# A change to a kernel

A Trainium2 kernel in raw Bass. Each change is traced through the code before it is run; then its result is given, and at the end why.

## The inputs

From the reference program:

~~~python
kernel_name = 'mk_adj_resnorm_d2_adj_r2_0b7c56'
~~~

The reference program's inputs, by name, type and shape:

~~~text
x: float32 [64, 128, 128]
adj: int32 [64, 128, 128]
nodemask: float32 [64, 128]
L0_gnn_W_fwd: float32 [128, 128]
L0_gnn_W_bwd: float32 [128, 128]
L0_gnn_W_loop: float32 [128, 128]
L0_gnn_Wg_fwd: float32 [128, 128]
L0_gnn_Wg_bwd: float32 [128, 128]
L0_gnn_Wg_loop: float32 [128, 128]
L0_gnn_b_fwd: float32 [39, 128]
L0_gnn_b_bwd: float32 [39, 128]
L0_gnn_b_loop: float32 [1, 128]
L0_gnn_bg_fwd: float32 [39, 128]
L0_gnn_bg_bwd: float32 [39, 128]
L0_gnn_bg_loop: float32 [1, 128]
L1_gnn_W: float32 [128, 128]
L1_gnn_a: float32 [256]
~~~

## The kernel

This version passes the check below. Parts that the changes do not touch are left out, as marked.

~~~python
import concourse.bass as bass
from concourse import mybir
from contextlib import ExitStack
F32 = mybir.dt.float32
BF16 = mybir.dt.bfloat16
I32 = mybir.dt.int32
ALU = mybir.AluOpType
ACT = mybir.ActivationFunctionType
X_AXIS = mybir.AxisListType.X
B, N, D = 64, 128, 128
G = 4
GROUPS = B // G
RING = 4
AGES = 5
RELATIONS = 39
EPS = 1e-5
SLOPE = 0.2
MASKED = -2.0 ** 126
FLOOR = -1e30
TINY = 1e-30
PARTS = 3
TERMS = PARTS * G * 2
class Group:
    def __init__(self, quad, offset, live=True):
        self.quad, self.offset, self.live = quad, offset, live
        self.slot = offset % RING
        self.half = offset % 2
        self.done = RING * quad + offset + 1
        self.loads = 16 * (quad + offset // RING + 1)
        self.stores = 16 * (2 * quad + offset // 2 + 2)
    def back(self, n):
        return Group(self.quad, self.offset - n)
def steps(engine, quad0, body):
    def step(quad, j, k):
        groups = []
        for age in range(AGES):
            live = k is None or 0 <= k - age < GROUPS
            groups.append(Group(quad, j - age, live))
        body(*groups)
    for k in range(RING):
        step(quad0, k, k)
    with engine.Fori(quad0 + 1, quad0 + GROUPS // RING) as quad:
        for j in range(RING):
            step(quad, j, None)
    for j in range(AGES - 1):
        step(quad0 + GROUPS // RING, j, GROUPS + j)
def wait_reuse(engine, semaphore, count):
    if not isinstance(count, int) or count > 0:
        engine.wait_ge(semaphore, count)
def gnn_kernel(nc, x_both, adj, w_loop, wT_loop, wgT_loop, b_loop, bg_loop, w_dir, wT_dir, wgT_dir, rel_bias,
               w_att, wT_att, a_att, identity, selectors, out):
    extra_dram = nc.dram_tensor("relation_messages", [N, B, D], F32, kind="Internal").ap()
    ctx = ExitStack()
    with ctx:
        def sb(name, shape, dt=F32):
            return ctx.enter_context(nc.sbuf_tensor(name, shape, dt))
        def sem(name):
            return ctx.enter_context(nc.semaphore(name))
        x_sb = sb("x_sb", [128, RING, 2, G, 128])
        adj_sb = sb("adj_sb", [N, RING, G, N], I32)
        extra_sb = sb("extra_sb", [N, RING, G, D])
        gate_sb = sb("gate_sb", [N, 2, G, D])
# ... lines 63 to 66 left out
        y_sb = sb("y_sb", [N, 2, G, D])
        stats1 = sb("stats1", [N, 2, G, 6])
        mv1 = sb("mv1", [N, 2, G, 2])
        norm1 = sb("norm1", [N, 2, 4, G])
        x1_sb = sb("x1_sb", [N, RING, G, D])
        x1T_sb = sb("x1T_sb", [D, 2, G, N])
        wh_sb = sb("wh_sb", [N, RING, G, D + 2])
        parts_sb = sb("parts_sb", [N, 2, PARTS, G, 2], BF16)
        rest_sb = sb("rest_sb", [N, 2, G, 2])
        rows_sb = sb("rows_sb", [TERMS, 2, N], BF16)
        slope_sb = sb("slope_sb", [N, 2, G, N])
        logit_sb = sb("logit_sb", [N, 2, G, N])
        rowmax = sb("rowmax", [N, 2, G])
        negmax = sb("negmax", [N, 2, G])
        e_sb = sb("e_sb", [N, 2, G, N])
        rowsum = sb("rowsum", [N, 2, G])
        safesum = sb("safesum", [N, 2, G])
        rinv = sb("rinv", [N, 2, G])
        eT_sb = sb("eT_sb", [N, 2, G, N])
        z_sb = sb("z_sb", [N, 2, G, D])
        stats2 = sb("stats2", [N, 2, G, 6])
        mv2 = sb("mv2", [N, 2, G, 2])
        norm2 = sb("norm2", [N, 2, 3, G])
# ... lines 90 to 95 left out
        ident = sb("ident", [128, 128])
# ... lines 97 to 105 left out
        neg_half = sb("neg_half", [N, G])
        eps_sb = sb("eps_sb", [N, G])
# ... lines 108 to 111 left out
        w1u = sb("w1u", [D, D + 2])
        a_sb = sb("a_sb", [D, 2])
# ... lines 114 to 133 left out
        def bank(name, free=(512,), dt=F32):
            return ctx.enter_context(nc.psum_tensor(name, [128, *free], dt))
        ps_t0 = bank("ps_t0", (G, 128))
        ps_t1 = bank("ps_t1", (G, 128))
        ps_hg = [bank(f"ps_hg{i}", (2, 256)) for i in range(2)]
# ... lines 139 to 141 left out
        ps_m = bank("ps_m", (G, 128))
        wh_ps = [t[:, 0:2 * (D + 2)].rearrange("p (b d) -> p b d", b=2) for t in (ps_w0, ps_w1)]
        rows_ps = ps_w0[0:TERMS, 384:448].bitcast(BF16)
# ... lines 145 to 148 left out
        s_stored = [sem(f"stored{i}") for i in range(2)]
        s_w0, s_w1 = sem("loop_weights_in"), sem("loop_biases_in")
        s_w2, s_w3 = sem("attention_weights_in"), sem("identity_in")
        names = ("hg_ready0 hg_ready1 gate_ready0 gate_ready1 vals_ready one_ready zero_ready over_ready total_ready "
                 "o_ready sum_ready y_ready stats1_ready mv1_ready negmean1_ready var1_ready rstd1_ready shift1_ready "
                 "x1_ready x1T_ready x1T_copied wh_ready0 wh_ready1 wh_copied hi_ready rest_ready mid_ready parts_ready "
                 "rows_ready rows_copied logit_ready slope_ready lrelu_ready rowmax_ready negmax_ready e_ready eT_ready "
                 "eT_copied m_ready safesum_ready rinv_ready z_ready stats2_ready mv2_ready negmean2_ready var2_ready "
                 "rstd2_ready out_ready")
        s = {name: sem(name) for name in names.split()}
        s_const = sem("constants_ready")
        s_setup_pe = sem("setup_products")
        s_setup_dve = sem("setup_copies")
# ... lines 162 to 165 left out
        REL_PE = RELATIONS + 5
        REL_DVE = 4 * RELATIONS + 4
        SETUP_COPIES = 10
        block = ctx.enter_context(nc.Block())
        @block.sync
        def _(sp):
            QUADS = GROUPS // RING
# ... lines 173 to 185 left out
            def store(g, first):
                at = RING * (g.quad - first) + g.offset
                sp.wait_ge(s["out_ready"], g.done)
                sp.dma_start(out[:, bass.ds(at * G, G), :], out_sb[:, g.half]).then_inc(s_stored[g.half], 16)
# ... lines 190 to 236 left out
        def _(pe):
            pe.wait_ge(s_w0, 48)
            nc.tensor.matmul(ps_o[:, 0, :], w_sb[:, :], wgT_sb[:, :], start=True, stop=True).then_inc(s_setup_pe, 1)
            pe.wait_ge(s_w2, 48)
            nc.tensor.matmul(ps_m[:, 0, 0:2], watt_sb[:, :], a_sb[:, :], start=True, stop=True)\
                .then_inc(s_setup_pe, 1)
            pe.wait_ge(s_const, 4)
            pe.wait_ge(s_setup_dve, SETUP_COPIES)
            pe.wait_ge(s_w3, 32)
            def h_g(a, p):
                nc.tensor.matmul(ps_hg[p][:, :, :], ones_bf[0:96, :], bias_bf[0:96, :, :], start=True, stop=False)
                for i in range(2):
                    last = nc.tensor.matmul(ps_hg[p][:, i, :], x_sb[:, a.slot, 1, 2 * p + i, :], whg[:, :],
                                            start=False, stop=(i == 1))
                last.then_inc(s[f"hg_ready{p}"], 1)
            def body(a, b, c, d, e):
                if b.live:
                    pe.wait_ge(s["one_ready"], b.done)
                    pe.wait_ge(s["vals_ready"], b.done)
                    wait_reuse(pe, s["y_ready"], c.done)
                    for i in range(G):
                        last = nc.tensor.matmul(ps_o[:, i, :], one_sb[:, b.half, i, :], vals_sb[:, b.half, i, :],
                                                start=True, stop=True)
                    last.then_inc(s["o_ready"], 1)
                if c.live:
                    pe.wait_ge(s["x1T_copied"], c.done)
                    wait_reuse(pe, s["rows_copied"], d.done)
                    for p in range(2):
                        if p == 1:
                            wait_reuse(pe, s["lrelu_ready"], d.done)
                        for i in range(2):
                            last = nc.tensor.matmul(wh_ps[p][:, i, :], x1T_sb[:, c.half, 2 * p + i, :], w1u[:, :],
                                                    start=True, stop=True)
                        last.then_inc(s[f"wh_ready{p}"], 1)
                if a.live:
                    pe.wait_ge(s_x[a.slot], a.loads)
                    wait_reuse(pe, s["vals_ready"], b.done)
                    h_g(a, 0)
                    h_g(a, 1)
                if c.live:
                    pe.wait_ge(s["parts_ready"], c.done)
                    pe.wait_ge(s["wh_copied"], c.done)
                    nc.tensor.transpose(rows_ps, parts_sb[:, c.half].rearrange("n p b t -> n (p b t)"),
                                        ident_bf[:, :]).then_inc(s["rows_ready"], 1)
                if d.live:
                    pe.wait_ge(s["e_ready"], d.done)
                    wait_reuse(pe, s["eT_copied"], e.done)
                    for i in range(G):
                        last = nc.tensor.transpose(ps_t1[:, i, :], e_sb[:, d.half, i, :], ident[:, :])
                    last.then_inc(s["eT_ready"], 1)
                if c.live:
                    pe.wait_ge(s["zero_ready"], c.done)
                    pe.wait_ge(s["rows_copied"], c.done)
                    nc.tensor.matmul(logit_ps, masked_ident[:, :], zero_sb[:, c.slot], start=True, stop=False)
                    nc.tensor.matmul(logit_ps, rows_sb[:, c.half, :], sel[:, 0], start=False, stop=False)
                    for i in range(G):
                        last = nc.tensor.matmul(logit_ps[:, i, :], sel[:, 1, i, :], rows_sb[:, c.half, :],
                                                start=False, stop=(i == G - 1))
                    last.then_inc(s["logit_ready"], 1)
                if d.live:
                    pe.wait_ge(s["eT_copied"], d.done)
                    wait_reuse(pe, s["z_ready"], e.done)
                    for i in range(G):
                        last = nc.tensor.matmul(ps_m[:, i, :], eT_sb[:, d.half, i, :], wh_sb[:, d.slot, i, 0:D],
                                                start=True, stop=True)
                    last.then_inc(s["m_ready"], 1)
                if b.live:
                    pe.wait_ge(s["x1_ready"], b.done)
                    wait_reuse(pe, s["x1T_copied"], c.done)
                    for i in range(G):
                        last = nc.tensor.transpose(ps_t0[:, i, :], x1_sb[:, b.slot, i, :], ident[:, :])
                    last.then_inc(s["x1T_ready"], 1)
            steps(pe, 0, body)
            pe.wait_ge(s_flag, 2)
            pe.wait_ge(s["x1T_copied"], GROUPS)
# ... lines 312 to 340 left out
        def _(act):
            act.dma_start(wgT_sb[:, :], wgT_loop).then_inc(s_w0, 16)
            act.dma_start(bias_in[:, 0:D], b_loop.broadcast_to([128, D])).then_inc(s_w1, 16)
            act.dma_start(bias_in[:, D:2 * D], bg_loop.broadcast_to([128, D])).then_inc(s_w1, 16)
            act.dma_start(watt_sb[:, :], w_att).then_inc(s_w2, 16)
            act.dma_start(w1u[:, 0:D], wT_att).then_inc(s_w2, 16)
            act.dma_start(a_sb[:, :], a_att).then_inc(s_w2, 16)
            act.dma_start(ident[:, :], identity).then_inc(s_w3, 16)
            act.dma_start(sel_f[:, :, :, :], selectors.rearrange("r (c b n) -> r c b n", c=2, b=G)).then_inc(s_w3, 16)
            act.wait_ge(s_const, 4)
            def body(a, b, c, d, e):
                if a.live:
                    act.wait_ge(s_adj[a.slot], a.loads)
                    wait_reuse(act, s["total_ready"], c.done)
                    nc.scalar.activation(adj_over[:, a.half], adj_sb[:, a.slot], ACT.Relu, bias=neg_one[:, :],
                                         accum_out=adj_sum[:, a.half:a.half + 1]).then_inc(s["over_ready"], 1)
                if c.live:
                    for p in range(2):
                        act.wait_ge(s[f"wh_ready{p}"], c.done)
                        last = nc.scalar.copy(wh_sb[:, c.slot, 2 * p:2 * p + 2, :], wh_ps[p])
                    last.then_inc(s["wh_copied"], 1)
                if d.live:
                    act.wait_ge(s["negmax_ready"], d.done)
                    for i in range(G):
                        last = nc.scalar.activation(e_sb[:, d.half, i, :], logit_sb[:, d.half, i, :], ACT.Exp,
                                                    bias=negmax[:, d.half, i:i + 1],
                                                    accum_out=rowsum[:, d.half, i:i + 1])
                    last.then_inc(s["e_ready"], 1)
                if a.live:
                    wait_reuse(act, s["vals_ready"], c.done)
                    for p in range(2):
                        act.wait_ge(s[f"hg_ready{p}"], a.done)
                        nc.scalar.activation(gate_sb[:, a.half, 2 * p:2 * p + 2, :], ps_hg[p][:, :, D:2 * D],
                                             ACT.Tanh, scale=0.5).then_inc(s[f"gate_ready{p}"], 1)
                if c.live:
                    act.wait_ge(s["rows_ready"], c.done)
                    wait_reuse(act, s["logit_ready"], e.done)
                    nc.scalar.copy(rows_sb[:, c.half, :], rows_ps).then_inc(s["rows_copied"], 1)
                if d.live:
                    act.wait_ge(s["eT_ready"], d.done)
                    nc.scalar.copy(eT_sb[:, d.half], ps_t1[:, :, :]).then_inc(s["eT_copied"], 1)
                if b.live:
                    act.wait_ge(s["shift1_ready"], b.done)
                    for i in range(G):
                        last = nc.scalar.activation(x1_sb[:, b.slot, i, :], y_sb[:, b.half, i, :], ACT.Identity,
                                                    bias=norm1[:, b.half, 3, i:i + 1],
                                                    scale=norm1[:, b.half, 2, i:i + 1])
                    last.then_inc(s["x1_ready"], 1)
                if c.live:
                    act.wait_ge(s["logit_ready"], c.done)
                    wait_reuse(act, s["lrelu_ready"], e.done)
                    nc.scalar.mul(slope_sb[:, c.half], logit_ps, SLOPE).then_inc(s["slope_ready"], 1)
                if b.live:
                    act.wait_ge(s["x1T_ready"], b.done)
                    wait_reuse(act, s["wh_ready1"], b.back(2).done)
                    nc.scalar.copy(x1T_sb[:, b.half], ps_t0[:, :, :]).then_inc(s["x1T_copied"], 1)
# ... lines 397 to 407 left out
        def _(dve):
# ... lines 409 to 436 left out
            nc.vector.tensor_copy(sel[:, :, :, :], sel_f[:, :, :, :]).then_inc(s_setup_dve, 1)
            dve.wait_ge(s_setup_pe, 2)
            nc.vector.tensor_copy(w1u[:, D:D + 2], ps_m[:, 0, 0:2]).then_inc(s_setup_dve, 1)
            def values(a, p):
                dve.wait_ge(s[f"gate_ready{p}"], a.done)
                return nc.vector.scalar_tensor_tensor(
                    vals_sb[:, a.half, 2 * p:2 * p + 2, :], gate_sb[:, a.half, 2 * p:2 * p + 2, :], 1.0,
                    ps_hg[p][:, :, 0:D], ALU.add, ALU.mult)
            def body(a, b, c, d, e, extra=False):
                if b.live:
                    dve.wait_ge(s["o_ready"], b.done)
                    wait_reuse(dve, s["x1_ready"], b.back(2).done)
                    messages = ps_o[:, :, :]
# ... lines 450 to 455 left out
                    nc.vector.scalar_tensor_tensor(y_sb[:, b.half], messages, 0.0, x_sb[:, b.slot, 0], ALU.max, ALU.add)\
                        .then_inc(s["y_ready"], 1)
                    dve.wait_ge(s["y_ready"], b.done)
                    for i in range(G):
                        last = nc.vector.bn_stats(stats1[:, b.half, i, :], y_sb[:, b.half, i, :])
                    last.then_inc(s["stats1_ready"], 1)
                if a.live:
                    dve.wait_ge(s_adj[a.slot], a.loads)
# ... lines 464 to 466 left out
                if b.live:
                    dve.wait_ge(s_const, 4)
                    dve.wait_ge(s["stats1_ready"], b.done)
                    for i in range(G):
                        last = nc.vector.bn_aggr(mv1[:, b.half, i, :], stats1[:, b.half, i, :])
                    last.then_inc(s["mv1_ready"], 1)
                if e.live:
                    dve.wait_ge(s["z_ready"], e.done)
                    for i in range(G):
                        last = nc.vector.bn_stats(stats2[:, e.half, i, :], z_sb[:, e.half, i, :])
                    last.then_inc(s["stats2_ready"], 1)
                if a.live:
                    values(a, 0)
                    wait_reuse(dve, s["logit_ready"], a.back(RING).done)
                    nc.vector.tensor_scalar(zero_sb[:, a.slot], adj_sb[:, a.slot], 0, None, ALU.is_equal)\
                        .then_inc(s["zero_ready"], 1)
                if e.live:
                    dve.wait_ge(s_const, 4)
                    dve.wait_ge(s["stats2_ready"], e.done)
                    for i in range(G):
                        last = nc.vector.bn_aggr(mv2[:, e.half, i, :], stats2[:, e.half, i, :])
                    last.then_inc(s["mv2_ready"], 1)
                if a.live:
                    values(a, 1).then_inc(s["vals_ready"], 1)
                if d.live:
                    dve.wait_ge(s["e_ready"], d.done)
                    nc.vector.tensor_scalar(safesum[:, d.half, :], rowsum[:, d.half, :], TINY, None, ALU.max)\
                        .then_inc(s["safesum_ready"], 1)
# ... lines 495 to 499 left out
                if d.live:
                    dve.wait_ge(s["safesum_ready"], d.done)
                    nc.vector.reciprocal(rinv[:, d.half, :], safesum[:, d.half, :]).then_inc(s["rinv_ready"], 1)
                if c.live:
# ... lines 504 to 506 left out
                if d.live:
                    dve.wait_ge(s["rinv_ready"], d.done)
                    dve.wait_ge(s["m_ready"], d.done)
                    if not c.live:
                        dve.wait_ge(s["out_ready"], d.back(2).done)
                    for i in range(G):
                        last = nc.vector.scalar_tensor_tensor(z_sb[:, d.half, i, :], ps_m[:, i, :],
                                                              rinv[:, d.half, i:i + 1], x1_sb[:, d.slot, i, :],
                                                              ALU.mult, ALU.add)
                        if i == 0 and c.live:
                            dve.wait_ge(s["rowmax_ready"], c.done)
                            nc.vector.tensor_scalar(negmax[:, c.half, :], rowmax[:, c.half, :], FLOOR, -1.0,
                                                    ALU.max, ALU.mult).then_inc(s["negmax_ready"], 1)
                    last.then_inc(s["z_ready"], 1)
                elif c.live:
# ... lines 522 to 524 left out
            steps(dve, 0, body)
# ... lines 526 to 562 left out
                def body_extra(a, b, c, d, e):
                    body(a, b, c, d, e, extra=True)
                steps(dve, GROUPS // RING, body_extra)
        @block.gpsimd
        def _(pool):
            nc.gpsimd.memset(neg_half[:, :], -0.5)
            nc.gpsimd.memset(zero_cols[:, :, :], 0.0)
            nc.gpsimd.memset(adj_total[:, :], 0.0)
            nc.gpsimd.memset(eps_sb[:, :], EPS).then_inc(s_const, 1)
            pool.wait_ge(s_const, 4)
            def scale(g, n, mv, norm):
                pool.wait_ge(s[f"mv{n}_ready"], g.done)
                nc.gpsimd.tensor_tensor(norm[:, g.half, 1, :], mv[:, g.half, :, 1], eps_sb[:, :], ALU.add)\
                    .then_inc(s[f"var{n}_ready"], 1)
                nc.gpsimd.tensor_scalar(norm[:, g.half, 0, :], mv[:, g.half, :, 0], -1.0, 1.0, ALU.mult, ALU.mult)\
                    .then_inc(s[f"negmean{n}_ready"], 1)
                pool.wait_ge(s[f"var{n}_ready"], g.done)
                nc.gpsimd.tensor_tensor(norm[:, g.half, 2, :], norm[:, g.half, 1, :], neg_half[:, :], ALU.pow)\
                    .then_inc(s[f"rstd{n}_ready"], 1)
            def body(a, b, c, d, e):
                if c.live:
                    e_cols = wh_sb[:, c.slot, :, D:D + 2]
                    pool.wait_ge(s["wh_copied"], c.done)
                    wait_reuse(pool, s["rows_ready"], e.done)
                    nc.gpsimd.tensor_tensor(parts_sb[:, c.half, 0], e_cols, zero_cols[:, :, :], ALU.add)\
                        .then_inc(s["hi_ready"], 1)
                    pool.wait_ge(s["hi_ready"], c.done)
                    nc.gpsimd.tensor_tensor(rest_sb[:, c.half], e_cols, parts_sb[:, c.half, 0], ALU.subtract)\
                        .then_inc(s["rest_ready"], 1)
                    pool.wait_ge(s["rest_ready"], c.done)
                    nc.gpsimd.tensor_tensor(parts_sb[:, c.half, 1], rest_sb[:, c.half], zero_cols[:, :, :], ALU.add)\
                        .then_inc(s["mid_ready"], 1)
                    pool.wait_ge(s["mid_ready"], c.done)
                    nc.gpsimd.tensor_tensor(parts_sb[:, c.half, 2], rest_sb[:, c.half], parts_sb[:, c.half, 1],
                                            ALU.subtract).then_inc(s["parts_ready"], 1)
                if b.live:
                    scale(b, 1, mv1, norm1)
                    pool.wait_ge(s["rstd1_ready"], b.done)
                    pool.wait_ge(s["negmean1_ready"], b.done)
                    nc.gpsimd.tensor_tensor(norm1[:, b.half, 3, :], norm1[:, b.half, 2, :], norm1[:, b.half, 0, :],
                                            ALU.mult).then_inc(s["shift1_ready"], 1)
                if a.live:
                    pool.wait_ge(s["over_ready"], a.done)
                    wait_reuse(pool, s["total_ready"], b.done)
                    nc.gpsimd.tensor_tensor(adj_total[:, :], adj_total[:, :], adj_sum[:, a.half:a.half + 1], ALU.add)\
                        .then_inc(s["total_ready"], 1)
                if e.live:
                    pool.wait_ge(s_stored[e.half], e.back(2).stores)
                    scale(e, 2, mv2, norm2)
                    pool.wait_ge(s_const, 4)
                    pool.wait_ge(s["rstd2_ready"], e.done)
                    pool.wait_ge(s["negmean2_ready"], e.done)
                    for i in range(G):
                        last = nc.gpsimd.tensor_scalar(out_sb[:, e.half, i, :], z_sb[:, e.half, i, :],
                                                       norm2[:, e.half, 0, i:i + 1], norm2[:, e.half, 2, i:i + 1],
                                                       ALU.add, ALU.mult)
                    last.then_inc(s["out_ready"], 1)
            steps(pool, 0, body)
            pool.wait_ge(s_flag, 4)
            some = pool.value_load(flag_sb[0:1, 0:1], min_val=0, max_val=N)
            with pool.If(some > 0):
                steps(pool, GROUPS // RING, body)
def kernel(x, adj, nodemask, L0_gnn_W_fwd, L0_gnn_W_bwd, L0_gnn_W_loop, L0_gnn_Wg_fwd, L0_gnn_Wg_bwd,
# ... lines 626 to 630 left out
    selectors = np.zeros((PARTS, G, 2, 2, G, N), np.float32)
    for b in range(G):
        for which in range(2):
# ... lines 634 to 636 left out
    def stacked(fwd, bwd):
        return np.stack([np.asarray(fwd), np.asarray(bwd)], axis=1)
    arrays = {
# ... lines 640 to 648 left out
        "identity": np.eye(128, dtype=np.float32),
# ... lines 650 to 653 left out
    ins = [nc.dram_tensor(name, a.shape, mybir.dt.from_np(a.dtype), kind="ExternalInput").ap()
           for name, a in arrays.items()]
    out = nc.dram_tensor("out", (N, B, D), F32, kind="ExternalOutput").ap()
# ... lines 657 to 660 left out
~~~

## The check

Each version is built for the chip and then run in the instruction-level simulator with its race detector on. The run must end, and the outputs must be finite and agree with the reference within bounds. A version can fail by a data race, a semaphore race, a deadlock, NaN or inf, wrong values, a read of memory that it has not written, or a refusal by the build. The simulator fills memory that was never written with NaN and refuses most reads of bytes that still belong to an earlier tile.

## Change 1, to the kernel above

~~~diff
--- before.py
+++ after.py
@@ -48,7 +48,7 @@
     if not isinstance(count, int) or count > 0:
         engine.wait_ge(semaphore, count)
 def gnn_kernel(nc, x_both, adj, w_loop, wT_loop, wgT_loop, b_loop, bg_loop, w_dir, wT_dir, wgT_dir, rel_bias,
-               w_att, wT_att, a_att, identity, selectors, out):
+               w_att, wT_att, a_att, centre, identity, selectors, out):
     extra_dram = nc.dram_tensor("relation_messages", [N, B, D], F32, kind="Internal").ap()
     ctx = ExitStack()
     with ctx:
@@ -64,12 +64,11 @@
         one_sb = sb("one_sb", [N, 2, G, N])
         zero_sb = sb("zero_sb", [N, RING, G, N], BF16)
         sum_sb = sb("sum_sb", [N, 2, G, D])
-        y_sb = sb("y_sb", [N, 2, G, D])
+        y_sb = sb("y_sb", [N, RING, G, D])
         stats1 = sb("stats1", [N, 2, G, 6])
         mv1 = sb("mv1", [N, 2, G, 2])
-        norm1 = sb("norm1", [N, 2, 4, G])
-        x1_sb = sb("x1_sb", [N, RING, G, D])
-        x1T_sb = sb("x1T_sb", [D, 2, G, N])
+        norm1 = sb("norm1", [N, RING, 2, G])
+        yT_sb = sb("yT_sb", [D, 2, G, N])
         wh_sb = sb("wh_sb", [N, RING, G, D + 2])
         parts_sb = sb("parts_sb", [N, 2, PARTS, G, 2], BF16)
         rest_sb = sb("rest_sb", [N, 2, G, 2])
@@ -81,12 +80,12 @@
         e_sb = sb("e_sb", [N, 2, G, N])
         rowsum = sb("rowsum", [N, 2, G])
         safesum = sb("safesum", [N, 2, G])
-        rinv = sb("rinv", [N, 2, G])
+        y_scale = sb("y_scale", [N, 2, G])
         eT_sb = sb("eT_sb", [N, 2, G, N])
         z_sb = sb("z_sb", [N, 2, G, D])
         stats2 = sb("stats2", [N, 2, G, 6])
         mv2 = sb("mv2", [N, 2, G, 2])
-        norm2 = sb("norm2", [N, 2, 3, G])
+        norm2 = sb("norm2", [N, 2, 5, G])
         out_sb = sb("out_sb", [N, 2, G, D])
         adj_over = sb("adj_over", [N, 2, G, N])
         adj_sum = sb("adj_sum", [N, 2])
@@ -109,7 +108,9 @@
         wgT_sb = sb("wgT_sb", [D, D])
         watt_sb = sb("watt_sb", [D, D])
         whg = sb("whg", [D, 2 * D])
+        w1u_raw = sb("w1u_raw", [D, D + 2])
         w1u = sb("w1u", [D, D + 2])
+        centre_sb = sb("centre_sb", [D, D])
         a_sb = sb("a_sb", [D, 2])
         wdir_sb = sb("wdir_sb", [D, 2, D])
         wgTdir_sb = sb("wgTdir_sb", [D, 2, D])
@@ -150,10 +151,10 @@
         s_w0, s_w1 = sem("loop_weights_in"), sem("loop_biases_in")
         s_w2, s_w3 = sem("attention_weights_in"), sem("identity_in")
         names = ("hg_ready0 hg_ready1 gate_ready0 gate_ready1 vals_ready one_ready zero_ready over_ready total_ready "
-                 "o_ready sum_ready y_ready stats1_ready mv1_ready negmean1_ready var1_ready rstd1_ready shift1_ready "
-                 "x1_ready x1T_ready x1T_copied wh_ready0 wh_ready1 wh_copied hi_ready rest_ready mid_ready parts_ready "
+                 "o_ready sum_ready y_ready stats1_ready mv1_ready var1_ready rstd1_ready "
+                 "yT_ready yT_copied wh_ready0 wh_ready1 wh_copied hi_ready rest_ready mid_ready parts_ready "
                  "rows_ready rows_copied logit_ready slope_ready lrelu_ready rowmax_ready negmax_ready e_ready eT_ready "
-                 "eT_copied m_ready safesum_ready rinv_ready z_ready stats2_ready mv2_ready negmean2_ready var2_ready "
+                 "eT_copied m_ready safesum_ready y_scale_ready square_ready eps_ready z_ready stats2_ready mv2_ready negmean2_ready var2_ready "
                  "rstd2_ready out_ready")
         s = {name: sem(name) for name in names.split()}
         s_const = sem("constants_ready")
@@ -165,7 +166,7 @@
         s_rel_pe, s_rel_dve, s_rel_act = sem("rel_products"), sem("rel_vector"), sem("rel_gates")
         REL_PE = RELATIONS + 5
         REL_DVE = 4 * RELATIONS + 4
-        SETUP_COPIES = 10
+        SETUP_COPIES = 11
         block = ctx.enter_context(nc.Block())
         @block.sync
         def _(sp):
@@ -237,9 +238,12 @@
         def _(pe):
             pe.wait_ge(s_w0, 48)
             nc.tensor.matmul(ps_o[:, 0, :], w_sb[:, :], wgT_sb[:, :], start=True, stop=True).then_inc(s_setup_pe, 1)
-            pe.wait_ge(s_w2, 48)
+            pe.wait_ge(s_w2, 64)
             nc.tensor.matmul(ps_m[:, 0, 0:2], watt_sb[:, :], a_sb[:, :], start=True, stop=True)\
                 .then_inc(s_setup_pe, 1)
+            pe.wait_ge(s_setup_dve, SETUP_COPIES - 1)
+            nc.tensor.matmul(ps_m[:, 1:3, :].rearrange("p a b -> p (a b)")[:, 0:D + 2], centre_sb[:, :], w1u_raw[:, :],
+                             start=True, stop=True).then_inc(s_setup_pe, 1)
             pe.wait_ge(s_const, 4)
             pe.wait_ge(s_setup_dve, SETUP_COPIES)
             pe.wait_ge(s_w3, 32)
@@ -258,32 +262,34 @@
                         last = nc.tensor.matmul(ps_o[:, i, :], one_sb[:, b.half, i, :], vals_sb[:, b.half, i, :],
                                                 start=True, stop=True)
                     last.then_inc(s["o_ready"], 1)
-                if c.live:
-                    pe.wait_ge(s["x1T_copied"], c.done)
-                    wait_reuse(pe, s["rows_copied"], d.done)
-                    for p in range(2):
-                        if p == 1:
-                            wait_reuse(pe, s["lrelu_ready"], d.done)
-                        for i in range(2):
-                            last = nc.tensor.matmul(wh_ps[p][:, i, :], x1T_sb[:, c.half, 2 * p + i, :], w1u[:, :],
-                                                    start=True, stop=True)
-                        last.then_inc(s[f"wh_ready{p}"], 1)
                 if a.live:
                     pe.wait_ge(s_x[a.slot], a.loads)
                     wait_reuse(pe, s["vals_ready"], b.done)
                     h_g(a, 0)
-                    h_g(a, 1)
+                if d.live:
+                    pe.wait_ge(s["e_ready"], d.done)
+                    wait_reuse(pe, s["eT_copied"], e.done)
+                    for i in range(G):
+                        last = nc.tensor.transpose(ps_t1[:, i, :], e_sb[:, d.half, i, :], ident[:, :])
+                    last.then_inc(s["eT_ready"], 1)
+                if b.live:
+                    pe.wait_ge(s["y_ready"], b.done)
+                    wait_reuse(pe, s["yT_copied"], c.done)
+                    for i in range(G):
+                        last = nc.tensor.transpose(ps_t0[:, i, :], y_sb[:, b.slot, i, :], ident[:, :])
+                    last.then_inc(s["yT_ready"], 1)
                 if c.live:
                     pe.wait_ge(s["parts_ready"], c.done)
                     pe.wait_ge(s["wh_copied"], c.done)
                     nc.tensor.transpose(rows_ps, parts_sb[:, c.half].rearrange("n p b t -> n (p b t)"),
                                         ident_bf[:, :]).then_inc(s["rows_ready"], 1)
                 if d.live:
-                    pe.wait_ge(s["e_ready"], d.done)
-                    wait_reuse(pe, s["eT_copied"], e.done)
-                    for i in range(G):
-                        last = nc.tensor.transpose(ps_t1[:, i, :], e_sb[:, d.half, i, :], ident[:, :])
-                    last.then_inc(s["eT_ready"], 1)
+                    pe.wait_ge(s["eT_copied"], d.done)
+                    wait_reuse(pe, s["z_ready"], e.done)
+                    for i in range(G):
+                        last = nc.tensor.matmul(ps_m[:, i, :], eT_sb[:, d.half, i, :], wh_sb[:, d.slot, i, 0:D],
+                                                start=True, stop=True)
+                    last.then_inc(s["m_ready"], 1)
                 if c.live:
                     pe.wait_ge(s["zero_ready"], c.done)
                     pe.wait_ge(s["rows_copied"], c.done)
@@ -293,22 +299,21 @@
                         last = nc.tensor.matmul(logit_ps[:, i, :], sel[:, 1, i, :], rows_sb[:, c.half, :],
                                                 start=False, stop=(i == G - 1))
                     last.then_inc(s["logit_ready"], 1)
-                if d.live:
-                    pe.wait_ge(s["eT_copied"], d.done)
-                    wait_reuse(pe, s["z_ready"], e.done)
-                    for i in range(G):
-                        last = nc.tensor.matmul(ps_m[:, i, :], eT_sb[:, d.half, i, :], wh_sb[:, d.slot, i, 0:D],
-                                                start=True, stop=True)
-                    last.then_inc(s["m_ready"], 1)
-                if b.live:
-                    pe.wait_ge(s["x1_ready"], b.done)
-                    wait_reuse(pe, s["x1T_copied"], c.done)
-                    for i in range(G):
-                        last = nc.tensor.transpose(ps_t0[:, i, :], x1_sb[:, b.slot, i, :], ident[:, :])
-                    last.then_inc(s["x1T_ready"], 1)
+                if a.live:
+                    h_g(a, 1)
+                if b.live:
+                    pe.wait_ge(s["yT_copied"], b.done)
+                    wait_reuse(pe, s["rows_copied"], c.done)
+                    for p in range(2):
+                        if p == 1:
+                            wait_reuse(pe, s["lrelu_ready"], c.done)
+                        for i in range(2):
+                            last = nc.tensor.matmul(wh_ps[p][:, i, :], yT_sb[:, b.half, 2 * p + i, :], w1u[:, :],
+                                                    start=True, stop=True)
+                        last.then_inc(s[f"wh_ready{p}"], 1)
             steps(pe, 0, body)
             pe.wait_ge(s_flag, 2)
-            pe.wait_ge(s["x1T_copied"], GROUPS)
+            pe.wait_ge(s["yT_copied"], GROUPS)
             nc.tensor.matmul(ps_t0[0:1, 0, 0:1], adj_high[:, :], ones_f[:, :], start=True, stop=True)\
                 .then_inc(s_flag, 1)
             pe.wait_ge(s_flag, 4)
@@ -343,57 +348,57 @@
             act.dma_start(bias_in[:, 0:D], b_loop.broadcast_to([128, D])).then_inc(s_w1, 16)
             act.dma_start(bias_in[:, D:2 * D], bg_loop.broadcast_to([128, D])).then_inc(s_w1, 16)
             act.dma_start(watt_sb[:, :], w_att).then_inc(s_w2, 16)
-            act.dma_start(w1u[:, 0:D], wT_att).then_inc(s_w2, 16)
+            act.dma_start(w1u_raw[:, 0:D], wT_att).then_inc(s_w2, 16)
             act.dma_start(a_sb[:, :], a_att).then_inc(s_w2, 16)
+            act.dma_start(centre_sb[:, :], centre).then_inc(s_w2, 16)
             act.dma_start(ident[:, :], identity).then_inc(s_w3, 16)
             act.dma_start(sel_f[:, :, :, :], selectors.rearrange("r (c b n) -> r c b n", c=2, b=G)).then_inc(s_w3, 16)
             act.wait_ge(s_const, 4)
+            def gates(a, p):
+                act.wait_ge(s[f"hg_ready{p}"], a.done)
+                nc.scalar.activation(gate_sb[:, a.half, 2 * p:2 * p + 2, :], ps_hg[p][:, :, D:2 * D],
+                                     ACT.Tanh, scale=0.5).then_inc(s[f"gate_ready{p}"], 1)
             def body(a, b, c, d, e):
+                if d.live:
+                    act.wait_ge(s["negmax_ready"], d.done)
+                    for i in range(G):
+                        last = nc.scalar.activation(e_sb[:, d.half, i, :], logit_sb[:, d.half, i, :], ACT.Exp,
+                                                    bias=negmax[:, d.half, i:i + 1],
+                                                    accum_out=rowsum[:, d.half, i:i + 1])
+                    last.then_inc(s["e_ready"], 1)
+                if a.live:
+                    wait_reuse(act, s["vals_ready"], c.done)
+                    gates(a, 0)
+                if d.live:
+                    act.wait_ge(s["eT_ready"], d.done)
+                    nc.scalar.copy(eT_sb[:, d.half], ps_t1[:, :, :]).then_inc(s["eT_copied"], 1)
+                if b.live:
+                    act.wait_ge(s["yT_ready"], b.done)
+                    wait_reuse(act, s["wh_ready1"], b.back(2).done)
+                    nc.scalar.copy(yT_sb[:, b.half], ps_t0[:, :, :]).then_inc(s["yT_copied"], 1)
+                if c.live:
+                    act.wait_ge(s["rows_ready"], c.done)
+                    wait_reuse(act, s["logit_ready"], e.done)
+                    nc.scalar.copy(rows_sb[:, c.half, :], rows_ps).then_inc(s["rows_copied"], 1)
                 if a.live:
                     act.wait_ge(s_adj[a.slot], a.loads)
                     wait_reuse(act, s["total_ready"], c.done)
                     nc.scalar.activation(adj_over[:, a.half], adj_sb[:, a.slot], ACT.Relu, bias=neg_one[:, :],
                                          accum_out=adj_sum[:, a.half:a.half + 1]).then_inc(s["over_ready"], 1)
                 if c.live:
-                    for p in range(2):
-                        act.wait_ge(s[f"wh_ready{p}"], c.done)
-                        last = nc.scalar.copy(wh_sb[:, c.slot, 2 * p:2 * p + 2, :], wh_ps[p])
-                    last.then_inc(s["wh_copied"], 1)
-                if d.live:
-                    act.wait_ge(s["negmax_ready"], d.done)
-                    for i in range(G):
-                        last = nc.scalar.activation(e_sb[:, d.half, i, :], logit_sb[:, d.half, i, :], ACT.Exp,
-                                                    bias=negmax[:, d.half, i:i + 1],
-                                                    accum_out=rowsum[:, d.half, i:i + 1])
-                    last.then_inc(s["e_ready"], 1)
-                if a.live:
-                    wait_reuse(act, s["vals_ready"], c.done)
-                    for p in range(2):
-                        act.wait_ge(s[f"hg_ready{p}"], a.done)
-                        nc.scalar.activation(gate_sb[:, a.half, 2 * p:2 * p + 2, :], ps_hg[p][:, :, D:2 * D],
-                                             ACT.Tanh, scale=0.5).then_inc(s[f"gate_ready{p}"], 1)
-                if c.live:
-                    act.wait_ge(s["rows_ready"], c.done)
-                    wait_reuse(act, s["logit_ready"], e.done)
-                    nc.scalar.copy(rows_sb[:, c.half, :], rows_ps).then_inc(s["rows_copied"], 1)
-                if d.live:
-                    act.wait_ge(s["eT_ready"], d.done)
-                    nc.scalar.copy(eT_sb[:, d.half], ps_t1[:, :, :]).then_inc(s["eT_copied"], 1)
-                if b.live:
-                    act.wait_ge(s["shift1_ready"], b.done)
-                    for i in range(G):
-                        last = nc.scalar.activation(x1_sb[:, b.slot, i, :], y_sb[:, b.half, i, :], ACT.Identity,
-                                                    bias=norm1[:, b.half, 3, i:i + 1],
-                                                    scale=norm1[:, b.half, 2, i:i + 1])
-                    last.then_inc(s["x1_ready"], 1)
-                if c.live:
                     act.wait_ge(s["logit_ready"], c.done)
                     wait_reuse(act, s["lrelu_ready"], e.done)
                     nc.scalar.mul(slope_sb[:, c.half], logit_ps, SLOPE).then_inc(s["slope_ready"], 1)
-                if b.live:
-                    act.wait_ge(s["x1T_ready"], b.done)
-                    wait_reuse(act, s["wh_ready1"], b.back(2).done)
-                    nc.scalar.copy(x1T_sb[:, b.half], ps_t0[:, :, :]).then_inc(s["x1T_copied"], 1)
+                if a.live:
+                    gates(a, 1)
+                if b.live:
+                    act.wait_ge(s["rstd1_ready"], b.done)
+                    for i in range(G):
+                        if i % 2 == 0:
+                            act.wait_ge(s[f"wh_ready{i // 2}"], b.done)
+                        last = nc.scalar.mul(wh_sb[:, b.slot, i, :], wh_ps[i // 2][:, i % 2, :],
+                                             norm1[:, b.slot, 1, i:i + 1])
+                    last.then_inc(s["wh_copied"], 1)
             steps(act, 0, body)
             act.wait_ge(s_flag, 4)
             some = act.value_load(flag_sb[0:1, 0:1], min_val=0, max_val=N)
@@ -436,7 +441,10 @@
             nc.vector.tensor_scalar(masked_ident[:, :], ident[:, :], MASKED, None, ALU.mult)
             nc.vector.tensor_copy(sel[:, :, :, :], sel_f[:, :, :, :]).then_inc(s_setup_dve, 1)
             dve.wait_ge(s_setup_pe, 2)
-            nc.vector.tensor_copy(w1u[:, D:D + 2], ps_m[:, 0, 0:2]).then_inc(s_setup_dve, 1)
+            nc.vector.tensor_copy(w1u_raw[:, D:D + 2], ps_m[:, 0, 0:2]).then_inc(s_setup_dve, 1)
+            dve.wait_ge(s_setup_pe, 3)
+            nc.vector.tensor_copy(w1u[:, :], ps_m[:, 1:3, :].rearrange("p a b -> p (a b)")[:, 0:D + 2])\
+                .then_inc(s_setup_dve, 1)
             def values(a, p):
                 dve.wait_ge(s[f"gate_ready{p}"], a.done)
                 return nc.vector.scalar_tensor_tensor(
@@ -445,7 +453,8 @@
             def body(a, b, c, d, e, extra=False):
                 if b.live:
                     dve.wait_ge(s["o_ready"], b.done)
-                    wait_reuse(dve, s["x1_ready"], b.back(2).done)
+                    if e.live:
+                        dve.wait_ge(s["stats2_ready"], e.done)
                     messages = ps_o[:, :, :]
                     if extra:
                         dve.wait_ge(s_extra[b.slot], b.loads - 16 * (GROUPS // RING))
@@ -453,11 +462,18 @@
                             .then_inc(s["sum_ready"], 1)
                         dve.wait_ge(s["sum_ready"], b.done - GROUPS)
                         messages = sum_sb[:, b.half]
-                    nc.vector.scalar_tensor_tensor(y_sb[:, b.half], messages, 0.0, x_sb[:, b.slot, 0], ALU.max, ALU.add)\
+                    nc.vector.scalar_tensor_tensor(y_sb[:, b.slot], messages, 0.0, x_sb[:, b.slot, 0], ALU.max, ALU.add)\
                         .then_inc(s["y_ready"], 1)
+                if e.live:
+                    dve.wait_ge(s_const, 4)
+                    dve.wait_ge(s["stats2_ready"], e.done)
+                    for i in range(G):
+                        last = nc.vector.bn_aggr(mv2[:, e.half, i, :], stats2[:, e.half, i, :])
+                    last.then_inc(s["mv2_ready"], 1)
+                if b.live:
                     dve.wait_ge(s["y_ready"], b.done)
                     for i in range(G):
-                        last = nc.vector.bn_stats(stats1[:, b.half, i, :], y_sb[:, b.half, i, :])
+                        last = nc.vector.bn_stats(stats1[:, b.half, i, :], y_sb[:, b.slot, i, :])
                     last.then_inc(s["stats1_ready"], 1)
                 if a.live:
                     dve.wait_ge(s_adj[a.slot], a.loads)
@@ -470,58 +486,52 @@
                     for i in range(G):
                         last = nc.vector.bn_aggr(mv1[:, b.half, i, :], stats1[:, b.half, i, :])
                     last.then_inc(s["mv1_ready"], 1)
-                if e.live:
-                    dve.wait_ge(s["z_ready"], e.done)
-                    for i in range(G):
-                        last = nc.vector.bn_stats(stats2[:, e.half, i, :], z_sb[:, e.half, i, :])
-                    last.then_inc(s["stats2_ready"], 1)
+                if d.live:
+                    dve.wait_ge(s["e_ready"], d.done)
+                    if not c.live:
+                        dve.wait_ge(s["square_ready"], d.back(2).done)
+                    nc.vector.tensor_scalar(safesum[:, d.half, :], rowsum[:, d.half, :], 0.5, None, ALU.max)\
+                        .then_inc(s["safesum_ready"], 1)
                 if a.live:
                     values(a, 0)
+                if d.live:
+                    dve.wait_ge(s["safesum_ready"], d.done)
+                    dve.wait_ge(s["rstd1_ready"], d.done)
+                    nc.vector.tensor_tensor(y_scale[:, d.half, :], safesum[:, d.half, :], norm1[:, d.slot, 1, :], ALU.mult)\
+                        .then_inc(s["y_scale_ready"], 1)
+                if a.live:
                     wait_reuse(dve, s["logit_ready"], a.back(RING).done)
                     nc.vector.tensor_scalar(zero_sb[:, a.slot], adj_sb[:, a.slot], 0, None, ALU.is_equal)\
                         .then_inc(s["zero_ready"], 1)
-                if e.live:
-                    dve.wait_ge(s_const, 4)
-                    dve.wait_ge(s["stats2_ready"], e.done)
-                    for i in range(G):
-                        last = nc.vector.bn_aggr(mv2[:, e.half, i, :], stats2[:, e.half, i, :])
-                    last.then_inc(s["mv2_ready"], 1)
-                if a.live:
-                    values(a, 1).then_inc(s["vals_ready"], 1)
-                if d.live:
-                    dve.wait_ge(s["e_ready"], d.done)
-                    nc.vector.tensor_scalar(safesum[:, d.half, :], rowsum[:, d.half, :], TINY, None, ALU.max)\
-                        .then_inc(s["safesum_ready"], 1)
+                if d.live:
+                    dve.wait_ge(s["y_scale_ready"], d.done)
+                    dve.wait_ge(s["m_ready"], d.done)
+                    if not c.live:
+                        dve.wait_ge(s["out_ready"], d.back(2).done)
+                    for i in range(G):
+                        last = nc.vector.scalar_tensor_tensor(z_sb[:, d.half, i, :], y_sb[:, d.slot, i, :],
+                                                              y_scale[:, d.half, i:i + 1], ps_m[:, i, :],
+                                                              ALU.mult, ALU.add)
+                    last.then_inc(s["z_ready"], 1)
                 if c.live:
                     dve.wait_ge(s["slope_ready"], c.done)
                     wait_reuse(dve, s["e_ready"], e.done)
                     nc.vector.tensor_tensor(logit_sb[:, c.half], logit_ps, slope_sb[:, c.half], ALU.max)\
                         .then_inc(s["lrelu_ready"], 1)
-                if d.live:
-                    dve.wait_ge(s["safesum_ready"], d.done)
-                    nc.vector.reciprocal(rinv[:, d.half, :], safesum[:, d.half, :]).then_inc(s["rinv_ready"], 1)
-                if c.live:
                     dve.wait_ge(s["lrelu_ready"], c.done)
                     nc.vector.tensor_reduce(rowmax[:, c.half, :], logit_sb[:, c.half], X_AXIS, ALU.max)\
                         .then_inc(s["rowmax_ready"], 1)
-                if d.live:
-                    dve.wait_ge(s["rinv_ready"], d.done)
-                    dve.wait_ge(s["m_ready"], d.done)
-                    if not c.live:
-                        dve.wait_ge(s["out_ready"], d.back(2).done)
-                    for i in range(G):
-                        last = nc.vector.scalar_tensor_tensor(z_sb[:, d.half, i, :], ps_m[:, i, :],
-                                                              rinv[:, d.half, i:i + 1], x1_sb[:, d.slot, i, :],
-                                                              ALU.mult, ALU.add)
-                        if i == 0 and c.live:
-                            dve.wait_ge(s["rowmax_ready"], c.done)
-                            nc.vector.tensor_scalar(negmax[:, c.half, :], rowmax[:, c.half, :], FLOOR, -1.0,
-                                                    ALU.max, ALU.mult).then_inc(s["negmax_ready"], 1)
-                    last.then_inc(s["z_ready"], 1)
-                elif c.live:
+                if a.live:
+                    values(a, 1).then_inc(s["vals_ready"], 1)
+                if c.live:
                     dve.wait_ge(s["rowmax_ready"], c.done)
                     nc.vector.tensor_scalar(negmax[:, c.half, :], rowmax[:, c.half, :], FLOOR, -1.0,
                                             ALU.max, ALU.mult).then_inc(s["negmax_ready"], 1)
+                if d.live:
+                    dve.wait_ge(s["z_ready"], d.done)
+                    for i in range(G):
+                        last = nc.vector.bn_stats(stats2[:, d.half, i, :], z_sb[:, d.half, i, :])
+                    last.then_inc(s["stats2_ready"], 1)
             steps(dve, 0, body)
             dve.wait_ge(s["total_ready"], GROUPS)
             nc.vector.memset(ones_f[:, :], 1.0).then_inc(s_flag, 1)
@@ -570,15 +580,6 @@
             nc.gpsimd.memset(adj_total[:, :], 0.0)
             nc.gpsimd.memset(eps_sb[:, :], EPS).then_inc(s_const, 1)
             pool.wait_ge(s_const, 4)
-            def scale(g, n, mv, norm):
-                pool.wait_ge(s[f"mv{n}_ready"], g.done)
-                nc.gpsimd.tensor_tensor(norm[:, g.half, 1, :], mv[:, g.half, :, 1], eps_sb[:, :], ALU.add)\
-                    .then_inc(s[f"var{n}_ready"], 1)
-                nc.gpsimd.tensor_scalar(norm[:, g.half, 0, :], mv[:, g.half, :, 0], -1.0, 1.0, ALU.mult, ALU.mult)\
-                    .then_inc(s[f"negmean{n}_ready"], 1)
-                pool.wait_ge(s[f"var{n}_ready"], g.done)
-                nc.gpsimd.tensor_tensor(norm[:, g.half, 2, :], norm[:, g.half, 1, :], neg_half[:, :], ALU.pow)\
-                    .then_inc(s[f"rstd{n}_ready"], 1)
             def body(a, b, c, d, e):
                 if c.live:
                     e_cols = wh_sb[:, c.slot, :, D:D + 2]
@@ -595,26 +596,42 @@
                     pool.wait_ge(s["mid_ready"], c.done)
                     nc.gpsimd.tensor_tensor(parts_sb[:, c.half, 2], rest_sb[:, c.half], parts_sb[:, c.half, 1],
                                             ALU.subtract).then_inc(s["parts_ready"], 1)
-                if b.live:
-                    scale(b, 1, mv1, norm1)
-                    pool.wait_ge(s["rstd1_ready"], b.done)
-                    pool.wait_ge(s["negmean1_ready"], b.done)
-                    nc.gpsimd.tensor_tensor(norm1[:, b.half, 3, :], norm1[:, b.half, 2, :], norm1[:, b.half, 0, :],
-                                            ALU.mult).then_inc(s["shift1_ready"], 1)
+                if e.live:
+                    pool.wait_ge(s_stored[e.half], e.back(2).stores)
+                    pool.wait_ge(s["safesum_ready"], e.done)
+                    nc.gpsimd.tensor_tensor(norm2[:, e.half, 0, :], safesum[:, e.half, :], safesum[:, e.half, :], ALU.mult)\
+                        .then_inc(s["square_ready"], 1)
+                    pool.wait_ge(s["square_ready"], e.done)
+                    nc.gpsimd.tensor_tensor(norm2[:, e.half, 1, :], norm2[:, e.half, 0, :], eps_sb[:, :], ALU.mult)\
+                        .then_inc(s["eps_ready"], 1)
+                    pool.wait_ge(s["eps_ready"], e.done)
+                    pool.wait_ge(s["mv2_ready"], e.done)
+                    nc.gpsimd.tensor_tensor(norm2[:, e.half, 3, :], mv2[:, e.half, :, 1], norm2[:, e.half, 1, :], ALU.add)\
+                        .then_inc(s["var2_ready"], 1)
+                    nc.gpsimd.tensor_scalar(norm2[:, e.half, 2, :], mv2[:, e.half, :, 0], -1.0, 1.0, ALU.mult, ALU.mult)\
+                        .then_inc(s["negmean2_ready"], 1)
+                    pool.wait_ge(s["var2_ready"], e.done)
+                    nc.gpsimd.tensor_tensor(norm2[:, e.half, 4, :], norm2[:, e.half, 3, :], neg_half[:, :], ALU.pow)\
+                        .then_inc(s["rstd2_ready"], 1)
+                if b.live:
+                    pool.wait_ge(s["mv1_ready"], b.done)
+                    nc.gpsimd.tensor_tensor(norm1[:, b.slot, 0, :], mv1[:, b.half, :, 1], eps_sb[:, :], ALU.add)\
+                        .then_inc(s["var1_ready"], 1)
+                    pool.wait_ge(s["var1_ready"], b.done)
+                    nc.gpsimd.tensor_tensor(norm1[:, b.slot, 1, :], norm1[:, b.slot, 0, :], neg_half[:, :], ALU.pow)\
+                        .then_inc(s["rstd1_ready"], 1)
                 if a.live:
                     pool.wait_ge(s["over_ready"], a.done)
                     wait_reuse(pool, s["total_ready"], b.done)
                     nc.gpsimd.tensor_tensor(adj_total[:, :], adj_total[:, :], adj_sum[:, a.half:a.half + 1], ALU.add)\
                         .then_inc(s["total_ready"], 1)
                 if e.live:
-                    pool.wait_ge(s_stored[e.half], e.back(2).stores)
-                    scale(e, 2, mv2, norm2)
                     pool.wait_ge(s_const, 4)
                     pool.wait_ge(s["rstd2_ready"], e.done)
                     pool.wait_ge(s["negmean2_ready"], e.done)
                     for i in range(G):
                         last = nc.gpsimd.tensor_scalar(out_sb[:, e.half, i, :], z_sb[:, e.half, i, :],
-                                                       norm2[:, e.half, 0, i:i + 1], norm2[:, e.half, 2, i:i + 1],
+                                                       norm2[:, e.half, 2, i:i + 1], norm2[:, e.half, 4, i:i + 1],
                                                        ALU.add, ALU.mult)
                     last.then_inc(s["out_ready"], 1)
             steps(pool, 0, body)
@@ -646,6 +663,7 @@
         "rel_bias": np.concatenate([np.asarray(t) for t in (L0_gnn_b_fwd, L0_gnn_bg_fwd, L0_gnn_b_bwd,
                                                             L0_gnn_bg_bwd)], axis=1),
         "w_att": L1_gnn_W, "wT_att": np.asarray(L1_gnn_W).T, "a_att": np.asarray(L1_gnn_a).reshape(2, D).T,
+        "centre": np.eye(D, dtype=np.float32) - np.float32(1.0 / D),
         "identity": np.eye(128, dtype=np.float32),
         "selectors": selectors.reshape(TERMS, 2 * G * N),
     }
~~~

### Trace

1. Hunks in order.
 - Signature and `arrays`: new input `centre`, identity minus 1/D.
 - Buffers: `y_sb` goes from 2 halves to 4 slots; `norm1` becomes [N, RING, 2, G]; `x1_sb` goes; `x1T_sb` becomes `yT_sb`; `rinv` becomes `y_scale`; `norm2` gets 5 rows; `w1u_raw` and `centre_sb` are new.
 - Semaphores: the x1, shift1, negmean1 and rinv names go; yT, y_scale, square and eps names come. `SETUP_COPIES` is 11.
 - PE: a third setup product in `ps_m`; `wh` moves from age c to age b, at the body's end; `h_g(a, 1)` moves behind the logits.
 - ACT: a fourth DMA on `s_w2`; split gates; `wh` is scaled while copied.
 - DVE: a second setup copy, `y_scale`, unnormalised z, and `stats2` at age d.
 - Pool: the epsilon of the second norm is scaled; norm1 is shortened.

2. Setup. ACT issues four DMAs on `s_w2`, so `pe.wait_ge(s_w2, 64)` is the full count. The 10th DVE increment is the `w1u_raw[:, D:D+2]` copy, after `s_setup_pe` 2. PE then waits for 10 and writes columns 128 to 257 of `ps_m`; DVE waits for 3 and copies to `w1u`; PE waits for 11. The bank's writer and reader alternate, and the 130 columns fit one bank. Both parts of `w1u_raw` are written before they are read. The earlier increments lie in left-out lines, but the old constant 10 counted the old last copy. Closed.

3. Arithmetic. The old x1 is (y − mean)·rstd. `centre` is symmetric, so yᵀ against `w1u` gives y·C·W, and the ACT `mul` by `norm1[..., 1]` supplies rstd before Pool reads the last two columns. New z = y·S·rstd + m, which is S times the old z plus a per-row constant. The second norm removes the constant and, with eps·S², the factor S. An unmasked row has S at least about 1, so the floor 0.5 does not act. In a fully masked row m is 0, S is 0.5, and the scaling still cancels. No zero enters the `pow`. Closed.

4. PSUM in step s, with a=s, b=s−1, c=s−2, d=s−3, e=s−4. The definitions of `logit_ps` and `ps_w1` are left out; the wait on `lrelu_ready` before p=1 is consistent with those two sharing a bank. `wh` of b in `ps_w0` waits for `rows_copied` of c; in `ps_w1` for `lrelu_ready` of c, and lrelu itself follows `slope_ready`. In the next step the rows transpose waits for `wh_copied` of the same group, and the logits follow it on PE. `h_g` waits for `vals_ready` of b before its first half, covering both. `ps_t0`, `ps_t1`, `ps_m` keep their reuse waits. Closed.

5. Could `y_sb` be overwritten early? Group g+4 writes the slot at step g+5. The z of g reads it at step g+3. DVE waits for `stats2_ready` of e=g+1, whose bn_stats followed z. PE's transpose of g precedes `o_ready` of g+4 in PE order, and matmuls complete in program order by the Trainium skill's TensorE page. In a second pass's early steps e is dead, but the earlier pass's last `z_ready` waits cover it.

6. `safesum`, two halves: DVE writes group s−3 at step s, while Pool squares s−5 at Pool step s−1. The explicit `square_ready` wait exists only `if not c.live`. Is the live case ordered? DVE waits for `e_ready` of d. The ACT exp follows ACT's `wh` mul of group s−2 at step s−1, which waited for `rstd1_ready`. Pool reaches that after the e block, where it waited for `square_ready`. ACT is strict FIFO by the skill's PSUM page. At k=18, c is dead and d=15 waits for square 13, from Pool step 17. Ordered in both cases.

7. `z_sb`: DVE writes s−3; Pool's output op read s−5 at step s−1, its last block. `m_ready` of d comes after the rows transpose of c on PE, which waited for `parts_ready` of c. Pool made those after the output op; each Q7 core takes instructions in turn, and completion needs all eight. So the live-c case holds; otherwise `out_ready` is waited for (k=18: group 13).

8. `mv1`: DVE writes b while Pool's read of b−2 must be over, and the `rstd1_ready` wait of d comes later in the body. But DVE waited at step s−1 for `gate_ready1` of group s−1, and ACT issued that gate after the mul of s−3 at step s−2, which waited for `rstd1_ready` of b−2. `mv2`: the same path in steady state. In the drain, k=17 writes e=13 over 11, covered by `m_ready` 13 through parts 14; k=18 by parts 15; k=19 by `out_ready` 13. Closed.

9. `norm1` ring: Pool rewrites a slot four groups later. DVE's y_scale of b−4 precedes `mv1_ready` of b, and z waited for it; ACT's read is covered by Pool's earlier `wh_copied` wait. `norm2` is rewritten after `s_stored` for e−2. `wh_sb`: ACT writes b after `wh_ready0` of b, later on PE than m of b−4. `yT_sb` waits for `wh_ready1` of b−2. `y_scale` is protected by DVE's own `z_ready` waits.

10. Deadlock, middle step s=8: PE's o 7 needs values 7 from step 7; h_g 8 half 0; ACT exp 5 needs negmax 5 from step 7; then eT 5 and y 7, yT 7. Rows 6 need parts 6, which need `wh_copied` 6 from step 7. Then m 5, rows copy 6, logits 6, h_g half 1. DVE's z 5 needs m 5, lrelu 6 needs slope 6, and values half 1 needs gate 1, issued after slope. `wh` 7 half 1 needs lrelu 6. ACT's mul 7 needs rstd1 7; Pool reaches it after mv2 4, early on DVE. No cycle. First trip: k=0 has only a; k=1 runs y, yT and `wh` of 0, with its reuse counts 0 or below skipped. Drain k=19: e=15 only, with stats2 15 made at k=18.

11. Operands: Pool touches SBUF only; z reads one PSUM tensor; ACT's scale is a [128,1] pointer, legal for ACTIVATE. Whether `nc.scalar.mul` accepts such an operand is the one builder point left, and the engine itself multiplies by a per-partition scale. `y_sb` grows 4 KiB while `x1_sb` frees 8 KiB. The load and relation lines are left out.

12. No fault is found. The riskiest access is the `safesum` rewrite against Pool's square, closed by the `e_ready` chain and, in the drain, by `dve.wait_ge(s["square_ready"], d.back(2).done)`. The forecast is a pass.

Verdict before the run: it passes the check (chance of passing: 84 in 100).

### Result

The version passed the check.

## Why change 1 passed

A near version failed with a data race:

~~~text
RaceCondition: Single-core race (core 0)
WRITE(safesum) without proper synchronization with prior op READ(safesum) which is Pool instruction #242, but this WRITE is only synchronized with Pool instructions through #241.
Prior Instruction I-3355 :  PL TensorTensor wait:S[safesum_ready]>=14 out=[dt.float32@norm2_set+20:[[40, 128], [1, 4]]] in=[dt.float32@safesum_set+4:[[8, 128], [1, 4]], dt.float32@safesum_set+4:[[8, 128], [1, 4]]] op=AluOpType.mult  update:S[square_ready]++1
[cut]
~~~

From that version to this one:

~~~diff
--- before.py
+++ after.py
@@ -489,4 +489,6 @@
                 if d.live:
                     dve.wait_ge(s["e_ready"], d.done)
+                    if not c.live:
+                        dve.wait_ge(s["square_ready"], d.back(2).done)
                     nc.vector.tensor_scalar(safesum[:, d.half, :], rowsum[:, d.half, :], 0.5, None, ALU.max)\
                         .then_inc(s["safesum_ready"], 1)
~~~

`safesum` has two halves, so group 15's DVE write at k=18 lands on the half holding group 13's sums. Pool squares those at its step 17. Here DVE's write must be ordered after Pool's earlier read by waits; the message enforces that.

While c is live, a chain does this. `dve.wait_ge(s["e_ready"], d.done)` follows an ACT exp, issued behind the previous step's `wh_sb` mul, which waited for `rstd1_ready`. Pool issues that rstd only after its e block, which waits for `square_ready`.

At k=17 b would be group 16, which is not live, so the chain has no mul or rstd1. What remains for k=18 is `e_ready` of 15, which goes back through the logits and the rows transpose to `parts_ready` of 15. Pool's last parts op stands directly before the square of 13. That fits the message: READ by #242, ordered only through #241. The cited op waits for `safesum_ready` 14, which is group 13's count, and reads the +4 half.

The near version lacks `if not c.live:` with `dve.wait_ge(s["square_ready"], d.back(2).done)`; the lines differ in nothing else. In the drain the condition is met only at k=18, with `d.back(2)` equal to 13.

The trace in hindsight. Step 6 decided it: it found both the live-c chain and the k=18 wait, and the near version's message names that read, group 13's square. Steps 2 and 4 rested partly on left-out lines: the earlier setup increments, and the definitions of `logit_ps` and `ps_w1`. Step 11 left open whether `nc.scalar.mul` takes a per-partition operand; the pass settles that for the builder and simulator only. Step 7's argument from Pool order over the Q7 cores is not run on a chip.

To carry over. When a double-buffered tile's reuse is ordered only through another group's work, check the drain steps where that group is no longer live, and find the explicit wait that replaces the chain.
